# A change to a kernel

A Trainium2 kernel in raw Bass. Each change is traced through the code before it is run; then its result is given, and at the end why.

## The inputs

The reference program's inputs, by name, type and shape:

~~~text
x: float32 [16, 64, 256]
ctx_768: float32 [16, 1024, 192]
L0_xattn_Wq: float32 [256, 256]
L0_xattn_bq: float32 [256]
L0_xattn_Wk: float32 [256, 192]
L0_xattn_bk: float32 [256]
L0_xattn_Wv: float32 [256, 192]
L0_xattn_bv: float32 [256]
L0_attn_w_qkv: float32 [256, 768]
L0_attn_ln_w: float32 [256]
L0_attn_w_proj: float32 [256, 256]
L0_ffn_gate_w: float32 [8, 256]
L0_ffn_w1: float32 [8, 256, 704]
L0_ffn_w2: float32 [8, 704, 256]
L0_ffn_w3: float32 [8, 256, 704]
L0_ffn_sw1: float32 [256, 384]
L0_ffn_sw2: float32 [384, 256]
L0_ffn_sw3: float32 [256, 384]
L1_xattn_Wq: float32 [256, 256]
L1_xattn_bq: float32 [256]
L1_xattn_Wkv: float32 [512, 192]
L1_xattn_bkv: float32 [512]
L1_xattn_Wo: float32 [256, 256]
L1_xattn_bo: float32 [256]
L1_attn_attention_mask: int32 [4, 512]
L1_attn_ln_attn_g: float32 [256]
L1_attn_ln_attn_b: float32 [256]
L1_attn_Wq: float32 [256, 256]
L1_attn_bq: float32 [256]
L1_attn_Wk: float32 [256, 256]
L1_attn_bk: float32 [256]
L1_attn_Wv: float32 [256, 256]
L1_attn_bv: float32 [256]
L1_attn_ln_conv_g: float32 [256]
L1_attn_ln_conv_b: float32 [256]
L1_attn_conv_w: float32 [256, 64, 4]
L1_attn_conv_b: float32 [256]
L1_attn_ln_boom_g: float32 [256]
L1_attn_ln_boom_b: float32 [256]
L1_attn_Wb: float32 [1024, 256]
L1_attn_bb: float32 [1024]
L1_attn_Wu: float32 [256, 1024]
L1_attn_bu: float32 [256]
L1_ffn_router_W: float32 [256, 8]
L1_ffn_router_b: float32 [8]
L1_ffn_W1: float32 [8, 256, 1024]
L1_ffn_b1: float32 [8, 1024]
L1_ffn_W2: float32 [8, 1024, 256]
L1_ffn_b2: float32 [8, 256]
L2_xattn_Wq: float32 [256, 512]
L2_xattn_Wk: float32 [192, 512]
L2_xattn_Wv: float32 [192, 512]
L2_xattn_Wo: float32 [512, 256]
L2_xattn_bo: float32 [256]
L2_attn_theta_log: float32 [128]
L2_attn_nu_log: float32 [128]
L2_attn_gamma_log: float32 [128]
L2_attn_B_re: float32 [128, 256]
L2_attn_B_im: float32 [128, 256]
L2_attn_C_re: float32 [256, 128]
L2_attn_C_im: float32 [256, 128]
L2_attn_D: float32 [256]
L2_ffn_Wg: float32 [256, 8]
L2_ffn_bg: float32 [8]
L2_ffn_W1: float32 [8, 256, 1024]
L2_ffn_W2: float32 [8, 256, 1024]
L2_ffn_W3: float32 [8, 1024, 256]
L3_xattn_Wq: float32 [256, 512]
L3_xattn_Wk: float32 [192, 512]
L3_xattn_Wv: float32 [192, 512]
L3_xattn_Wo: float32 [512, 256]
L3_xattn_bo: float32 [256]
L3_attn_in_proj_w: float32 [256, 1024]
L3_attn_conv_w: float32 [512, 1, 3]
L3_attn_conv_b: float32 [512]
L3_attn_x_proj_w: float32 [512, 544]
L3_attn_dt_proj_w: float32 [512, 512]
L3_attn_dt_proj_b: float32 [512]
L3_attn_out_proj_w: float32 [512, 256]
L3_attn_A_log: float32 [512, 16]
L3_attn_D_param: float32 [512]
L3_ffn_k0: bool [512, 1024]
L3_ffn_k1: bool [1024, 1024]
L3_ffn_k2: bool [1024, 256]
L3_ffn_s0: float32 []
L3_ffn_s1: float32 []
L3_ffn_s2: float32 []
~~~

## The kernel

This version passes the check below. Parts that the changes do not touch are left out, as marked.

~~~python
import concourse.bass as bass
from concourse import mybir
from contextlib import ExitStack
F32 = mybir.dt.float32
F32R = mybir.dt.float32r
U8 = mybir.dt.uint8
I32 = mybir.dt.int32
ALU = mybir.AluOpType
ACT = mybir.ActivationFunctionType
AX = mybir.AxisListType
P = 128
B, S, D = 16, 64, 256
T = B * S
NT = T // P
DC = D // P
SK, CC = 1024, 192
C1 = CC - P
KT = SK // P
HALF = 512
# ... lines 20 to 68 left out
        self.block, self.ended, self.all_before = chip.block, chip.stage_ended, 5 * before
# ... lines 70 to 77 left out
        def _(pe):
            self.begin(pe, "tensor")
            body(pe)
            pe.drain()
            pe.sem_inc(self.ended, 1)
    def vector(self, body):
        @self.block.vector
        def _(dve):
            self.begin(dve, "vector")
            body(dve)
            dve.drain()
            dve.sem_inc(self.ended, 1)
    def scalar(self, body):
        @self.block.scalar
        def _(act):
            self.begin(act, "scalar")
            body(act)
            act.drain()
            act.sem_inc(self.ended, 1)
    def gpsimd(self, body):
        @self.block.gpsimd
        def _(pool):
            self.begin(pool, "gpsimd")
            body(pool)
            pool.sem_inc(self.ended, 1)
    def sync(self, body):
        @self.block.sync
        def _(sync):
            self.begin(sync, "sync")
            body(sync)
            sync.drain()
            sync.sem_inc(self.ended, 1)
# ... lines 110 to 118 left out
        self.chip, self.nc = chip, chip.nc
# ... lines 120 to 133 left out
        self.chip.names = n = self.chip.names + 1
        return self.stack.enter_context(self.nc.sbuf_tensor(f"buf{n}", list(shape), dtype))
    def psum(self, *shape):
        self.chip.names = n = self.chip.names + 1
# ... lines 138 to 157 left out
    def __init__(self, chip, st, src, twice=False, ahead=False):
        self.src, self.twice, self.n, self.ahead = src, twice, chip.norm, ahead
        self.measured, self.rooted = st.sems(2)
        self.raw = st.sbuf(P, NT, 6)
    def tile(self, dve, j):
        n = self.n
        if self.ahead and j == NT - 1:
            return
        dve.bn_stats(self.raw[:, j, :], self.src[:, j, :]).then_inc(self.measured, 1)
        dve.wait_ge(self.measured, 2 * j + 1)
        dve.bn_aggr(n.mv[:, j, :], self.raw[:, j, :]).then_inc(self.measured, 1)
# ... lines 169 to 196 left out
class Ahead:
    def __init__(self, chip, st, statistics, keep, tiles):
        self.chip, self.statistics, self.keep, self.tiles = chip, statistics, keep, tiles
        self.links = 0
        self.rooted, self.inverted, self.normed, self.turned = st.sems(4)
        chip.normed_tiles = tiles
    def normalise(self, pool, tiles):
        n, s, at = self.chip.norm, self.statistics, slice(tiles.start, tiles.stop)
        pool.wait_ge(s.measured, 2 * tiles.stop)
        c = Chain(pool, self.rooted, self.links)
        c.link(pool.tensor_scalar(n.spread[:, at], n.mv[:, at, 1], EPS, None, ALU.add))
        c.link(pool.tensor_tensor(n.rstd[:, at], n.spread[:, at], n.minus_half[:, at], ALU.pow))
        self.links += c.n
        for j in tiles:
            pool.tensor_scalar(self.keep[:, j, :], s.src[:, j, :], n.mv[:, j, 0:1], n.rstd[:, j:j + 1],
                               ALU.subtract, ALU.mult).then_inc(self.normed, 1)
    def wait_normed(self, eng):
        eng.wait_ge(self.normed, self.tiles)
# ... lines 215 to 228 left out
    def turn(self, pe, acc):
        for j in range(HT):
            pe.wait_ge(self.normed, j + 1)
            for c in range(DC):
                ins = pe.transpose(acc(c, j), self.keep[:, j, tile(c)], self.chip.ident[:, :])
        ins.then_inc(self.turned, 1)
    def copy(self, act, acc, dst, gain=None):
        act.wait_ge(self.turned, 1)
        for c in range(DC):
            if gain is None:
                act.copy(dst[:, c, halves(0)], acc(c))
            else:
                act.activation(dst[:, c, halves(0)], acc(c), ACT.Identity, bias=gain[:, 1, c:c + 1], scale=gain[:, 0, c:c + 1])
class FirstHalf:
    def __init__(self, chip, st, statistics, keep, dst, banks):
        self.chip, self.statistics, self.keep, self.dst, self.banks = chip, statistics, keep, dst, banks
        self.scaled, self.by_act, self.by_dve, self.turned = st.sems(4)
        chip.normed_tiles = HT
# ... lines 247 to 266 left out
    def on_scalar(self, act, meanwhile=None):
# ... lines 268 to 272 left out
        def normalise(j):
            act.activation(self.keep[:, j, :], src[:, j, :], ACT.Identity, bias=n.shift[:, j:j + 1], scale=n.rstd[:, j:j + 1]
                           ).then_inc(self.by_act, 1)
# ... lines 276 to 294 left out
        self.chip, self.landed = chip, landed
    def one_tile(self, dve, c, X, j):
        chip, n = self.chip, self.chip.norm
# ... lines 298 to 318 left out
        for x, roots_at, scaled_at, tiles in ((0, 6, 11, (4, 5)), (1, 14, 16, (7,))):
# ... lines 320 to 325 left out
class StepWeights:
# ... lines 327 to 338 left out
    def keep(self, act, banks, out, dram, a):
        act.wait_ge(self.filled, a + 1)
        act.copy(out[:, a, :], banks[a][:, :]).then_inc(self.copied, 1)
# ... lines 342 to 346 left out
class FirstKeys:
    UNITS = 6
# ... lines 349 to 394 left out
    for _ in range(n):
# ... lines 396 to 412 left out
def normed_jobs(chip, src, keep, dst, ident, jobs, loads=(), gain=None, twice=False, sets=(), setup=None, early=None,
# ... lines 414 to 417 left out
    first, chip.normed_tiles = chip.normed_tiles, 0
    late, chip.late = chip.late, None
# ... lines 420 to 425 left out
    with Stage(chip) as st:
# ... lines 427 to 433 left out
        statistics = Statistics(chip, st, stats, ahead=ahead is not None) if stats is not None else None
        next_norm = Ahead(chip, st, statistics, ahead, NT - 1) if ahead is not None else None
        features = Features(first, both, dve_copied, act_copied)
# ... lines 437 to 445 left out
        def turn_rest(pe):
            if first:
                turn_tiles(pe, range(HT, NT))
                if sets:
                    pe.wait_ge(cleared, len(sets))
        features.turn_rest = turn_rest
# ... lines 452 to 455 left out
        turn, counts = [], {"act": 0, "dve": 0}
        for _, _, _, on, _ in jobs:
# ... lines 458 to 465 left out
        def wait_written(pe, i):
            pe.wait_ge(done[jobs[i][3]], turn[i])
        block = st.block()
# ... lines 469 to 473 left out
        def copy_by_act(act, c, h):
            if gain is None:
                return act.copy(to(c, h), source(c, h))
            return act.activation(to(c, h), source(c, h), ACT.Identity, bias=gain[:, 1, c:c + 1], scale=gain[:, 0, c:c + 1])
        @block.sync
        def _(sync):
            st.clear_other_set(sync)
            chip.load_far(sync, loads)
            if also is not None:
                also(sync)
            if "sync" in work:
                work["sync"](sync)
# ... lines 486 to 537 left out
        def _(act):
            def normalise(j):
                act.activation(keep[:, j, :], src[:, j, :], ACT.Identity, bias=shift[:, j:j + 1], scale=rstd[:, j:j + 1]
                               ).then_inc(act_normed, 1)
            if late:
                late.on_scalar(act, last_measured, last_rooted, normalise)
            else:
# ... lines 545 to 547 left out
                for j in by_scalar:
                    normalise(j)
# ... lines 550 to 575 left out
        def _(pe):
# ... lines 577 to 584 left out
            for i, (half, pairs, (r, w), on, write) in enumerate(jobs):
                if i == rest_at:
                    turn_rest(pe)
                if needs and i in needs:
                    if i == min(needs):
                        chip.wait_far(pe)
                    pe.wait_ge(done[jobs[needs[i]][3]], turn[needs[i]])
                if half + 1 > halves_in:
                    halves_in = half + 1
                    features.wait(pe, half)
# ... lines 595 to 608 left out
            def _(pool):
                if "pool" in work:
                    work["pool"](pool)
                if next_norm:
                    next_norm.scale(pool)
def matmul_jobs(chip, jobs, loads, setup=None, nbanks=6, then=None, stats=None, twice=False, ahead=(), also=None, first=None,
                between=None):
    nc = chip.nc
    with Stage(chip) as st:
# ... lines 618 to 621 left out
        turn, counts = [], {"act": 0, "dve": 0}
        for _, _, on, _ in jobs:
            counts[on] += 1
            turn.append(counts[on])
        statistics = Statistics(chip, st, stats, twice=twice) if stats is not None else None
        spare = st.psum(P, HALF)
        block = st.block()
        @block.sync
        def _(sync):
            st.clear_other_set(sync)
            for dst, src in loads[0::2]:
                sync.dma_start(dst, src).then_inc(loaded, 16)
            chip.load_far(sync, ahead)
            if also is not None:
                also(sync)
            chip.wait_far(sync)
        @block.tensor
        def _(pe):
            if loads:
                pe.wait_ge(loaded, 16 * len(loads))
            if setup is not None:
                pe.wait_ge(prepared, 1)
            for n, (pairs, (r, w), on, write) in enumerate(jobs):
                if n >= nbanks:
                    before = jobs[n - nbanks][2]
                    pe.wait_ge(done[before], turn[n - nbanks])
                for k, (lhsT, rhs) in enumerate(pairs):
                    ins = pe.matmul(banks[n % nbanks][rows(r), 0:w], lhsT, rhs, start=(k == 0),
                                    stop=(k == len(pairs) - 1))
                ins.then_inc(filled, 1)
            if statistics:
                idle_products(chip, pe, spare, 4)
        @block.scalar
        def _(act):
            for dst, src in loads[1::2]:
                act.dma_start(dst, src).then_inc(loaded, 16)
            if loads:
                act.wait_ge(loaded, 16 * len(loads))
            if first is not None:
                first(act)
            for n, (pairs, (r, w), on, write) in enumerate(jobs):
                if on == "act":
                    act.wait_ge(filled, n + 1)
                    write(act, banks[n % nbanks][rows(r), 0:w]).then_inc(act_done, 1)
            if "act" in then:
                then["act"](act, done)
            if statistics:
                statistics.root(act)
        @block.vector
        def _(dve):
# ... lines 672 to 678 left out
            for n, (pairs, (r, w), on, write) in enumerate(jobs):
# ... lines 680 to 682 left out
                if statistics:
                    dve.wait_ge(dve_done, turn[n])
# ... lines 685 to 693 left out
            def _(pool):
                then["pool"](pool, done)
def rows(r):
    return r if isinstance(r, slice) else slice(0, r)
def copy_out(dst):
    def write(eng, acc):
        return eng.copy(dst, acc) if is_scalar_engine(eng) else eng.tensor_copy(dst, acc)
# ... lines 701 to 710 left out
        self.chip = chip
# ... lines 712 to 720 left out
        chip, par = self.chip, self.par
# ... lines 722 to 766 left out
def lru(chip, X, xn, xnT, ident, w, front, ahead):
# ... lines 768 to 770 left out
    with ExitStack() as es:
# ... lines 772 to 782 left out
        def recurrence(st, turned, banks, features, act_steps, statistics, next_norm):
# ... lines 784 to 790 left out
            def on_pe(pe):
                for h in range(2):
                    features.wait(pe, h)
                    for n, wt in enumerate((Bre, Bim)):
# ... lines 795 to 798 left out
                        if h == 0 and n == 0:
                            features.turn_rest(pe)
# ... lines 801 to 897 left out
        chip.names = n = chip.names + 1
        return es.enter_context(chip.nc.sbuf_tensor(f"buf{n}", list(shape), dtype))
    return sb
def tile(j):
    return slice(j * P, (j + 1) * P)
# ... lines 903 to 905 left out
def binary_mlp(chip, X, xn, xnT, ident, w, front, ahead):
# ... lines 907 to 909 left out
    with ExitStack() as es:
# ... lines 911 to 920 left out
        def mlp(st, turned, banks, features, act_steps, statistics, next_norm):
# ... lines 922 to 932 left out
            def on_pe(pe):
                for g in range(4):
                    h = g // 2
                    if g % 2 == 0:
                        features.wait(pe, h)
# ... lines 938 to 1039 left out
def conv_pool_mlp(chip, X, xn, xnT, ident, w, front, ahead):
# ... lines 1041 to 1044 left out
    with ExitStack() as es:
# ... lines 1046 to 1051 left out
        with ExitStack() as inner:
# ... lines 1053 to 1059 left out
            def convolved(st, turned, banks, features, act_steps, statistics, next_norm):
                biased, filled, summed = st.sems(3)
                def on_pe(pe):
                    for j in range(NT):
                        if j % 4 == 0:
                            features.wait(pe, j // 4)
# ... lines 1066 to 1091 left out
        def pooled(st, turned, banks, features, act_steps, statistics, next_norm):
# ... lines 1093 to 1097 left out
            def on_pe(pe):
                def project(j):
                    x = j % 2
                    if j < 2:
                        features.wait(pe, j)
# ... lines 1103 to 1106 left out
                    if j == 0:
                        features.turn_rest(pe)
# ... lines 1109 to 1124 left out
                for i in range(NT + 2):
                    if i < NT:
                        project(i)
                    if i == NT:
                        pe.wait_ge(evicted, 2 * NT - 2)
                        next_norm.turn(pe, lambda c, j: turned[c][0][:, tile(j)])
# ... lines 1131 to 1172 left out
            def on_act(act):
                for j in range(NT - 2):
                    next_norm.root(act, j)
                next_norm.copy(act, lambda c: turned[c][0][:, :], aT, gains[:, 2])
# ... lines 1177 to 1180 left out
        normed_jobs(chip, H, xn, aT, ident, [], gain=gains[:, 1], stats=H, ahead=xn, own=pooled,
                    then={"act": lambda act, done: work["act"](act)})
# ... lines 1183 to 1189 left out
        def add_bias(st, turned, banks, features, act_steps, statistics, next_norm):
            return {"pool": lambda pool: pool.tensor_tensor(X[:, :, :], X[:, :, :], bu[:, :].unsqueeze(1).broadcast_to([P, NT, D]), ALU.add
                                                                ).then_inc(chip.last_bias_added, 1)}
        normed_jobs(chip, H, xn, aT, ident, jobs, gain=gains[:, 2], rest_at=2, own=add_bias)
# ... lines 1194 to 1202 left out
        matmul_jobs(chip, jobs, [], stats=X, ahead=ahead)
# ... lines 1204 to 1212 left out
def gate_products(chip, X, xn, xnT, ident, gate, gate_bias, logits, loads):
    QUARTERS, ROOM = 4, 32
    TOKENS = T // QUARTERS
    def by_quarters(st, turned, banks, features, act_steps, statistics, next_norm):
# ... lines 1217 to 1219 left out
        def on_pool(pool):
            pool.memset(wide[:, :, :], 0.0).then_inc(widened, 1)
            pool.wait_ge(widened, 1)
            pool.tensor_copy(wide[:, :, 0:E], gate).then_inc(widened, 1)
        def on_tensor(pe):
            pe.wait_ge(widened, 2)
            for h in range(2):
                features.wait(pe, h)
                for k in range(DC):
                    for q in range(2 * h, 2 * h + 2):
                        ins = pe.matmul(sums[q * ROOM:q * ROOM + ROOM, :], wide[:, k, :], xnT[:, k, q * TOKENS:(q + 1) * TOKENS],
                                        start=(k == 0), stop=(k == DC - 1))
            ins.then_inc(filled, 1)
            pe.wait_ge(flattened, 1)
# ... lines 1234 to 1247 left out
    normed_jobs(chip, X, xn, xnT, ident, [], loads=loads, both=True, own=by_quarters)
# ... lines 1249 to 1315 left out
TILES = 26
# ... lines 1317 to 1322 left out
def routed_experts(chip, X, xn, xnT, ident, logits, K, tables, width, gated, loads_of, ahead, shared=None, step=None, first_kv=None):
# ... lines 1324 to 1331 left out
    with ExitStack() as es:
        sb = buffers(chip, es)
        choice = Choice(sb, logits, K)
        tiles, base, grid = sb(P, E), sb(P, E), sb(P, TILES * E)
# ... lines 1336 to 1341 left out
        def place(c, dve, pos, count):
# ... lines 1343 to 1346 left out
            c.link(dve.tensor_reduce(tiles[:, :], g, AX.X, ALU.add))
            c.link(dve.tensor_tensor(g, lower[:, :].rearrange("p (a b) -> p a b", b=E),
                                     tiles[:, :].unsqueeze(1).broadcast_to(square), ALU.mult))
# ... lines 1350 to 1352 left out
        def tabulate(c, dve):
            g = grid[:, :].rearrange("p (a b) -> p a b", b=E)
            wide = [P, TILES, E]
            c.link(dve.scalar_tensor_tensor(out=base[:, :], in0=tiles[:, :], scalar=float(P), in1=base[:, :],
# ... lines 1357 to 1365 left out
        with Stage(chip) as st:
# ... lines 1367 to 1385 left out
            steps, ranked, numbered, placed, tabled, shifted, exp_done = st.sems(7)
# ... lines 1387 to 1397 left out
            statistics = Statistics(chip, st, X, ahead=True)
# ... lines 1399 to 1577 left out
            def _(act):
                def take_out(n, x):
                    act.wait_ge(turned, n + 1)
                    wait_past(act, up_filled, (n - 1) * M)
                    act.copy(taken[x][:, :, :], acc_turn[:, :, :]).then_inc(taken_ready, 1)
# ... lines 1583 to 1589 left out
                act.wait_ge(shifted, 1)
# ... lines 1591 to 1597 left out
                for i in rounds(act, count):
                    for x in range(2):
# ... lines 1600 to 1614 left out
                        if gated:
                            act.wait_ge(down_filled, n + 1)
                            wait_past(act, written[x], i * 16)
                            act.copy(given[x][:, :], acc_down[x][:, :]).then_inc(given_ready, 1)
# ... lines 1619 to 1637 left out
            def _(dve):
# ... lines 1639 to 1652 left out
                choice.shift(dve).then_inc(shifted, 1)
# ... lines 1654 to 1734 left out
        routed_experts(chip, X, xn, xnT, ident, logits, 2, tables, HID, True, loads_of, ahead, (s1, s3, s2, hid_s), first_kv=chip.first_kv)
# ... lines 1736 to 1751 left out
        routed_experts(chip, X, xn, xnT, ident, logits, 1, tables, 1024, False, loads_of, ahead, step=chip.step_parts)
# ... lines 1753 to 1758 left out
        self.chip, self.w = chip, w
# ... lines 1760 to 1766 left out
def capacity_experts(chip, X, xn, xnT, ident, w, front, ahead):
# ... lines 1768 to 1775 left out
    with ExitStack() as es:
# ... lines 1777 to 1817 left out
        with Stage(chip) as st:
# ... lines 1819 to 1834 left out
            (turned, taken_ready, up_filled, silu_done, hid_ready, down_filled, out_ready, turned_back, given_ready,
             added, steps, ranked, numbered, placed, found, shifted, exp_done) = st.sems(17)
# ... lines 1837 to 1839 left out
            statistics = Statistics(chip, st, X, ahead=True)
# ... lines 1841 to 1983 left out
            def _(act):
                def take_out(e):
# ... lines 1986 to 1988 left out
                    act.copy(taken[e % 2][:, :, :], acc_turn[:, :, 0:CAP]).then_inc(taken_ready, 1)
# ... lines 1990 to 1994 left out
                act.wait_ge(shifted, 1)
                choice.exponent(act).then_inc(exp_done, 1)
                take_out(0)
                for e in range(E):
# ... lines 1999 to 2011 left out
                    act.copy(out[:, :, :], acc_down[:, :, 0:CAP]).then_inc(out_ready, 1)
                next_norm.on_scalar(act)
            @block.vector
            def _(dve):
# ... lines 2016 to 2053 left out
                choice.shift(dve).then_inc(shifted, 1)
# ... lines 2055 to 2091 left out
def one_head_xattn(chip, X, xn, xnT, ident, w, front, ahead):
# ... lines 2093 to 2095 left out
    with ExitStack() as es:
# ... lines 2097 to 2139 left out
        with Stage(chip) as st:
# ... lines 2141 to 2145 left out
            acc_s = [st.psum(P, SK) for _ in range(2)]
# ... lines 2147 to 2154 left out
            first_features = acc_s[0].rearrange("p (c t) -> p c t", c=DC)
            block = st.block()
            @block.sync
            def _(sync):
                st.clear_other_set(sync)
                load_pairs(3)(sync)
                for p in range(RING, PAIRS):
                    if p != TURNED:
                        sync.wait_ge(scored, p - RING + 1)
                        load_keys(sync, p)
                    sync.wait_ge(mixed_filled, p - RING + 1)
                    load_context(sync, p)
                chip.load_far(sync, ahead)
                chip.wait_far(sync)
# ... lines 2169 to 2179 left out
            def _(pe):
# ... lines 2181 to 2221 left out
                def turn(p):
                    pe.wait_ge(exp_done, p + 1)
                    if p:
                        pe.wait_ge(turned_copied, p)
                    for k in range(KT):
                        ins = pe.transpose(acc_t[:, k, :], probs[p % 2][:, tile(k)], ident[:, :])
                    ins.then_inc(turned, 1)
# ... lines 2229 to 2264 left out
            def _(pool):
                chip.phases.table(pool)
                pool.wait_ge(chip.context_in[TURNED % RING], 32 * (TURNED // RING) + 32)
                for x in range(2):
                    pool.tensor_copy(rest[x][:, :, :].rearrange("p k (h c) -> p h k c", h=2),
                                     ctx[TURNED % RING][x][:, :, P:CC].rearrange("p (h k) c -> p h k c", h=2)).then_inc(rest_ready, 1)
                next_norm.normalise(pool, range(0, HT))
                next_norm.normalise(pool, range(HT, next_norm.tiles))
            @block.scalar
            def _(act):
# ... lines 2275 to 2281 left out
                def keep_mixed(p):
# ... lines 2283 to 2286 left out
                    act.copy(m1[0:C1, :], acc_m1).then_inc(mixed_copied, 1)
# ... lines 2288 to 2298 left out
            def _(dve):
                def largest(p):
                    v = slice(p, p + 1)
                    dve.wait_ge(scored, p + 1)
                    dve.tensor_reduce(negmax[:, v], acc_s[p % 2][:, :], AX.X, ALU.max, negate=True).then_inc(max_ready, 1)
# ... lines 2304 to 2340 left out
        self.chip = chip
# ... lines 2342 to 2374 left out
def load_tokens(chip, X, ident, w, load_first, load_later, weights):
    with Stage(chip) as st:
# ... lines 2377 to 2381 left out
        spare = st.psum(P, HALF)
        statistics = Statistics(chip, st, X)
        block = st.block()
        @block.vector
        def _(dve):
            dve.memset(chip.norm.eps[:, :], EPS).then_inc(eps_set, 1)
            dve.memset(chip.norm.minus_half[:, :], -0.5)
            dve.memset(chip.zeros[:, :], 0.0).then_inc(zeroed, 1)
            for j in range(NT):
                if j % 2 == 0:
                    dve.wait_ge(x_in[j // 2], 16)
                statistics.tile(dve, j)
            weights.spread_biases(dve, spread)
            statistics.close(dve)
            weights.keep(dve, acc_whole, acc_row, acc_bias, filled)
        @block.scalar
        def _(act):
            for to, source in chip.phases.loads:
                act.dma_start(to, source).then_inc(phases_in, 16)
            act.wait_ge(phases_in, 16 * len(chip.phases.loads))
            chip.phases.exponents(act)
            act.wait_ge(eps_set, 1)
            statistics.root(act)
        @block.gpsimd
        def _(pool):
            chip.phases.angle(pool)
        @block.tensor
        def _(pe):
            pe.wait_ge(zeroed, 1)
            pe.wait_ge(ident_in, 16)
            idle_products(chip, pe, spare, 2)
            weights.products(pe, acc_whole, acc_row, acc_bias, spread, filled)
        @block.sync
        def _(sync):
            st.clear_other_set(sync)
            for n in range(4):
                sync.dma_start(X[:, 2 * n:2 * n + 2, :], w["x"][:, 2 * n:2 * n + 2, :]).then_inc(x_in[n], 16)
            sync.dma_start(ident[:, :], w["identity"]).then_inc(ident_in, 16)
            for to, source in chip.first_loads + weights.loads(w):
                sync.dma_start(to, source).then_inc(chip.query_weights_in, 16)
            load_first(sync)
            load_later(sync)
            sync.wait_ge(zeroed, 1)
            sync.wait_ge(ident_in, 16)
            chip.wait_far(sync)
def attend_eight(chip, X, xn, xnT, q0, q1, Wv0, Wv1, Wo, bias, first, first_scores, w, ident, ahead):
# ... lines 2428 to 2430 left out
    ROWS = 2 * P
    TURN_AT, SPREAD_AT = 5, 7
    with Stage(chip) as st:
# ... lines 2434 to 2440 left out
        acc_s = st.psum(P, KT, ROWS)
# ... lines 2442 to 2445 left out
        spare = acc_v.rearrange("p i t -> p (i t)")
# ... lines 2447 to 2450 left out
        statistics = Statistics(chip, st, X, ahead=True)
        next_norm = Ahead(chip, st, statistics, xn, NT - 1)
        first_features = acc_s[:, 0:KT // 2, :].rearrange("p (c n) r -> p c (n r)", c=DC)
        block = st.block()
# ... lines 2455 to 2457 left out
        def _(sync):
            st.clear_other_set(sync)
            chip.load_far(sync, ahead)
            for b in range(1, B):
                x = b % 2
                if b >= 2:
                    sync.wait_ge(scored, 4 * b - 4)
                sync.dma_start(ct0[x][:, :], w["ctxT"][b, 0:P]).then_inc(keys_in[x], 16)
                for h in range(2):
                    sync.dma_start(ct1[x][h * C1:h * C1 + C1, :], w["ctxT"][b, P:CC, halves(h)]
                                   ).then_inc(keys_in[x], 16)
                if b >= 2:
                    sync.wait_ge(mixed, 2 * b - 2)
                sync.dma_start(ctx[x][:, :, :], w["ctx"][b]).then_inc(ctx_in[x], 16)
            chip.wait_far(sync)
# ... lines 2473 to 2495 left out
        def _(pe):
            def scores(p):
# ... lines 2498 to 2502 left out
                for n in range(2):
                    pe.wait_ge(shifted, 2 * p - 1 + n)
# ... lines 2505 to 2583 left out
            for p in range(PAIRS + 3):
# ... lines 2585 to 2592 left out
                if p == PAIRS:
                    pe.wait_ge(shifted, 2 * PAIRS - 1)
# ... lines 2595 to 2609 left out
        def _(act):
            def copy_top(p):
                act.wait_ge(top_spread, p + 1)
                if p:
                    act.wait_ge(shifted, 2 * p)
                act.copy(most_all[:, :], acc_tops[:, 2:4, :].rearrange("p u r -> p (u r)")).then_inc(spread_copied, 1)
            def exponent(p, n):
                t = probsT[p % 2][:, 4 * n:4 * n + 4, :]
                act.wait_ge(shifted, 2 * p + n + 1)
# ... lines 2619 to 2645 left out
        def _(dve):
# ... lines 2647 to 2655 left out
            def shift(p):
# ... lines 2657 to 2660 left out
                for n in range(2):
                    dve.tensor_tensor(probsT[p % 2][:, 4 * n:4 * n + 4, :], acc_s[:, 4 * n:4 * n + 4, :],
                                      most_all[:, :].unsqueeze(1).broadcast_to([P, 4, ROWS]), ALU.subtract
                                      ).then_inc(shifted, 1)
# ... lines 2665 to 2679 left out
            for p in range(PAIRS + 3):
                if p == 0:
# ... lines 2682 to 2684 left out
                    dve.sem_inc(shifted, 2)
# ... lines 2686 to 2697 left out
class FirstScores:
    SCORES_AT, FIND_AT, TURN_AT, TOP_AT, SPREAD_AT, SHIFT_AT, FREE_AT = 14, 15, 16, 17, 18, 19, 22
    def __init__(self, chip, sb, ident, ct0, ct1, q0, q1):
        self.chip, self.ident, self.ct0, self.ct1, self.q0, self.q1 = chip, ident, ct0, ct1, q0, q1
# ... lines 2702 to 2708 left out
        self.acc_s = scores
# ... lines 2710 to 2713 left out
        self.before = [None] * 6 + [0, 1, 2, 3, None, None, 4, 5]
# ... lines 2715 to 2761 left out
    def copy_top(self, act, done):
        act.wait_ge(self.top_spread, 1)
        act.copy(self.most_all[:, :], self.acc_tops[:, 2:4, :].rearrange("p u r -> p (u r)")).then_inc(self.spread_copied, 1)
# ... lines 2765 to 2832 left out
def sixteen_head_xattn(chip, X, xn, xnT, ident, w, front, ahead):
# ... lines 2834 to 2838 left out
    UNITS = 4
    HT = KT // 2
    with ExitStack() as es:
# ... lines 2842 to 2875 left out
        with Stage(chip) as st:
# ... lines 2877 to 2886 left out
            acc_s = [st.psum(P, HALF) for _ in range(UNITS)]
# ... lines 2888 to 2902 left out
            def _(sync):
                st.clear_other_set(sync)
                chip.load_far(sync, ahead)
                for b in range(2, B):
                    x = b % 2
                    sync.wait_ge(kv_filled, after_first(2 * PER_BATCH * (b - 1)))
                    sync.dma_start(ct0[x][:, :], w["ctxT"][b, 0:P]).then_inc(ctx_in[x], 16)
                    for g in range(2):
                        sync.dma_start(ct1[x][g * C1:g * C1 + C1, :], w["ctxT"][b, P:CC]).then_inc(ctx_in[x], 16)
                chip.wait_far(sync)
# ... lines 2913 to 2937 left out
            def _(pe):
# ... lines 2939 to 2971 left out
                def turn(s, i):
                    pe.wait_ge(exp_done, UNITS * s + i + 1)
                    if i >= 2:
                        pe.wait_ge(copied_by_dve, 3 * s + i - 1)
                    elif s and i == 1:
                        pe.wait_ge(copied_by_act, s)
                    elif s:
                        pe.wait_ge(copied_by_dve, 3 * s)
                    for k in range(HT):
                        ins = pe.transpose(acc_t[i % 2][:, k, :], probs[s % 2][:, i, tile(k)], ident[:, :])
                    ins.then_inc(turned, 1)
# ... lines 2983 to 3011 left out
                for s in range(STEPS + 3):
# ... lines 3013 to 3017 left out
                    if 1 <= s <= STEPS:
                        turn(s - 1, 0)
                        turn(s - 1, 1)
# ... lines 3021 to 3026 left out
                    if 1 <= s <= STEPS:
                        turn(s - 1, 2)
                        turn(s - 1, 3)
                idle_products(chip, pe, acc_s[0], 6)
            @block.scalar
            def _(act):
                def project_out(n):
# ... lines 3034 to 3040 left out
                    else:
                        if j == 0 and b >= 3:
                            act.wait_ge(mixed, PER_BATCH * (b - 2))
                        act.copy(v[b % 3][:, 2 * j:2 * j + 2, :], bank(n).rearrange("p (k d) -> p k d", k=2)
                                 ).then_inc(kv_ready, 1)
                def exponent(s, i):
# ... lines 3047 to 3050 left out
                    act.activation(probs[s % 2][:, i, :], acc_s[i][:, :], ACT.Exp, bias=negmax[:, x, h, i:i + 1],
# ... lines 3052 to 3057 left out
                def keep_last(s):
# ... lines 3059 to 3061 left out
                    act.copy(probsT[:, s % 2, 3, :, :], acc_t[1][:, :, :]).then_inc(copied_by_act, 1)
# ... lines 3063 to 3075 left out
            def _(dve):
                def largest(s, i):
                    dve.wait_ge(scored, UNITS * s + i + 1)
                    dve.tensor_reduce(negmax[:, s // 2 % 2, s % 2, i:i + 1], acc_s[i][:, :], AX.X, ALU.max, negate=True
# ... lines 3080 to 3136 left out
def selective_scan(chip, X, xn, xnT, ident, w, front, ahead):
# ... lines 3138 to 3140 left out
    with ExitStack() as es:
# ... lines 3142 to 3153 left out
        with ExitStack() as inner:
# ... lines 3155 to 3160 left out
            def prepared_by_halves(st, turned, banks, features, act_steps, statistics, next_norm):
# ... lines 3162 to 3185 left out
                def on_pe(pe):
# ... lines 3187 to 3220 left out
                    def turn(q):
                        h, r = q // 2, q % 2
                        pe.wait_ge(du_ready, q + 1)
                        if q == 0:
                            pe.wait_ge(rows_ready, 1)
                        if q >= 2:
                            pe.wait_ge(copied, q - 1)
                        for y in range(2):
                            for j in range(4):
                                ins = pe.transpose(pairs[r][y][:, tile(j)], du[:, 2 * r + y, tile(4 * h + j)], ident[:, :])
                        ins.then_inc(turned_back, 1)
                    for m in range(C):
                        from_features(m, m, 0)
                        if m == 1:
                            features.turn_rest(pe)
                    features.wait(pe, 1)
# ... lines 3237 to 3251 left out
                    turn(0)
                    step(1, 2)
                    turn(1)
                    step(1, 3)
                    turn(2)
                    for i in range(EARLY_GATES, 2 * C - 2):
                        gates(i)
                    turn(3)
                    for i in range(2 * C - 2, 2 * C):
                        gates(i)
                def on_act(act, done):
# ... lines 3263 to 3265 left out
                    def keep_later(m):
                        act.wait_ge(filled, C + m + 1)
                        act.copy(by_batch(m, 1, 1), banks[(C + m) % RING].rearrange("p (b s) -> p b s", s=S)).then_inc(act_kept, 1)
# ... lines 3269 to 3272 left out
                    def keep_rows(h):
                        act.wait_ge(projected, h + 1)
                        act.copy(bc[:, halves(h)], acc_x[h][0:2 * NS, :]).then_inc(rows_kept, 1)
# ... lines 3276 to 3289 left out
                    def keep_turned(q):
                        act.wait_ge(turned_back, q + 1)
                        for y in range(2):
                            ins = act.copy(turned_to(q, y), turned_from(q, y))
# ... lines 3294 to 3323 left out
                    act.copy(brows[:, :, :], acc_rows[:, :, 0:NS]).then_inc(rows_ready, 1)
# ... lines 3325 to 3399 left out
        ROUNDS, UNITS = C // 2 * NS, C * NS
        with Stage(chip) as st:
# ... lines 3402 to 3408 left out
            statistics = Statistics(chip, st, X)
# ... lines 3410 to 3416 left out
            def _(sync):
                st.clear_other_set(sync)
                for m in range(ROUNDS):
                    if m >= 2 and m % 2 == 0:
                        sync.wait_ge(read_by_pool, m)
                    elif m >= 2:
                        sync.wait_ge(read_by_dve, m - 1)
                    sync.dma_start(crow[m % 2][:, :], rows_dram[m % NS:m % NS + 1, :].broadcast_to([P, T])
                                   ).then_inc(rows_in[m % 2], 16)
                    if m == 2:
                        chip.load_far(sync, ahead)
                chip.wait_far(sync)
# ... lines 3429 to 3571 left out
def local_attention(chip, X, xn, xnT, ident, w, W, ahead):
    nc = chip.nc
    DH = 16
    GROUPS = NT
# ... lines 3576 to 3586 left out
    with ExitStack() as es:
# ... lines 3588 to 3592 left out
        with ExitStack() as inner:
# ... lines 3594 to 3601 left out
            with Stage(chip) as st:
# ... lines 3603 to 3611 left out
                def _(sync):
                    st.clear_other_set(sync)
                    chip.load_far(sync, [(Wp[:, :, :], w["w_proj"]), (mask[:, :], w["side"]), (lnw[:, :], w["ln_w"]),
                                         (twice_in[:, :], w["twice"]), (causal_in[:, :, :], w["causal"])])
                @block.gpsimd
                def _(pool):
                    pool.memset(v[:, :, :, DH:2 * DH], 0.0)
                    chip.wait_far(pool)
                    pool.tensor_copy(twice[:, :], twice_in[:, :]).then_inc(chip.mask_ready, 1)
                    pool.tensor_copy(causal[:, :, :], causal_in[:, :, :]).then_inc(chip.mask_ready, 1)
                    for h in range(2):
                        pool.wait_ge(steps, 3 * h + 3)
                        for j in range(HT * h, HT * h + HT):
                            pool.tensor_scalar(qk[:, j, 1, :], qk[:, j, 1, :], std[:, 2 * j + 1:2 * j + 2], None, ALU.mult
                                               ).then_inc(k_scaled, 1)
                @block.tensor
                def _(pe):
# ... lines 3629 to 3635 left out
                    def turn(u):
                        i, c, h = units[u]
                        pe.wait_ge((q_scaled, k_scaled)[i], HT * h + HT)
                        for q in range(HT):
                            ins = pe.transpose(into[u][:, tile(q)], qk[:, HT * h + q, i, tile(c)], ident[:, :])
                        ins.then_inc(unit_turned, 1)
# ... lines 3642 to 3655 left out
                    for u in range(4):
                        turn(u)
# ... lines 3658 to 3668 left out
                    turn(4)
                    pe.wait_ge(dve_kept, 1)
                    turn(5)
                @block.scalar
                def _(act):
                    def copy(j):
                        act.wait_ge(qk_filled, j + 1)
                        act.copy(qk[:, j, :, :].rearrange("p n d -> p (n d)"), pair[j % 2][:, :]).then_inc(qk_copied, 1)
# ... lines 3677 to 3685 left out
                    copy(0)
                    copy(1)
                    act.wait_ge(xn_turned, HT)
                    act.copy(xnT[:, 0, halves(1)], rest[0][:, :]).then_inc(c0_copied, 1)
                    for j in range(2, 5):
                        copy(j)
                    root(0)
                    for j in range(5, NT):
                        copy(j)
# ... lines 3695 to 3766 left out
        with Stage(chip) as st:
            probs = [st.sbuf(P, 2, DC, 2, 2, S) for _ in range(3)]
            probsT = [st.sbuf(P, 2, 4, P) for _ in range(2)]
            largest, total = ([st.sbuf(P, 16) for _ in range(2)] for _ in range(2))
            mT = [st.sbuf(P, 4, P) for _ in range(2)]
            acc_s = [st.psum(P, 2, 8, S) for _ in range(2)]
# ... lines 3773 to 3782 stand in the diff
            @block.sync
            def _(sync):
                st.clear_other_set(sync)
                for scratch in (chip.sent_rows, chip.done_rows):
                    sync.dma_start(scratch.rearrange("(n p) d -> p n d", p=P),
                                   chip.zeros[:, :].unsqueeze(1).broadcast_to([P, TILES, D])
                                   ).then_inc(chip.rows_cleared, 16)
                slots = E * int(T / E * 1.25)
                sync.dma_start(chip.slots_sent[0:slots].rearrange("(n p) d -> p n d", p=P),
                               chip.zeros[:, :].unsqueeze(1).broadcast_to([P, slots // P, D])
                               ).then_inc(chip.slots_cleared, 16)
                for scratch in (chip.slots_done, chip.slots_early):
                    last = scratch.shape[0] - 1
# ... lines 3796 to 3801 stand in the diff
                    s = acc_s[g % 2]
                    if g == 0:
                        pe.wait_ge(chip.mask_ready, 2)
                    if g >= 2:
                        pe.wait_ge(shifted, g - 1)
# ... lines 3807 to 3819 left out
                def turn(g, x):
                    pe.wait_ge(normed, g + 1)
                    if g or x:
                        pe.wait_ge(turned_copied, 2 * g + x)
                    for y in range(2):
                        for c in range(DC):
                            ins = pe.transpose(acc_t[:, 2 * y + c, :],
                                               probs[g % 3][:, y, c, x, :, :].rearrange("p n s -> p (n s)"), ident[:, :])
                    ins.then_inc(turned, 1)
# ... lines 3829 to 3848 left out
                    if g:
                        pe.wait_ge(added, g)
                    for i in range(4):
                        ins = pe.matmul(acc_y[:, 0:D], mT[g % 2][:, i, :], Wp[:, i, :], start=(i == 0), stop=(i == 3))
                    ins.then_inc(y_filled, 1)
# ... lines 3854 to 3859 stand in the diff
                        mix(i - 3)
                    if 0 <= i - 2 < GROUPS:
                        turn(i - 2, 1)
                    if i >= 4:
                        output(i - 4)
                idle_products(chip, pe, spare, 4)
            @block.scalar
            def _(act):
                def exponent(g):
                    act.wait_ge(shifted, g + 1)
                    act.activation(blocks(probs[g % 3]), blocks(probs[g % 3]), ACT.Exp).then_inc(exp_done, 1)
                def keep(g, x):
# ... lines 3872 to 3874 left out
                    act.copy(probsT[g % 2][:, x, :, :], acc_t[:, :, :]).then_inc(turned_copied, 1)
                def keep_mixed(g):
# ... lines 3877 to 3879 left out
                    for n in range(2):
                        ins = act.copy(mT[g % 2][:, 2 * n:2 * n + 2, :],
# ... lines 3882 to 3887 left out
                for i in range(GROUPS + 4):
                    if 0 <= i - 2 < GROUPS:
                        keep(i - 2, 0)
                    if 0 <= i - 3 < GROUPS:
                        keep_mixed(i - 3)
                    if 0 <= i - 2 < GROUPS:
                        keep(i - 2, 1)
                    if i < GROUPS:
# ... lines 3896 to 3901 stand in the diff
                def shift(g):
                    t, m = blocks(probs[g % 3]), largest[g % 2]
                    s = acc_s[g % 2].rearrange("p y i s -> p (y i) s")
                    dve.wait_ge(scored, g + 1)
                    dve.tensor_reduce(m[:, :], s, AX.X, ALU.max).then_inc(max_ready, 1)
# ... lines 3907 to 3909 left out
                    dve.tensor_tensor(t, s, m[:, :].unsqueeze(2).broadcast_to([P, 16, S]), ALU.subtract
                                      ).then_inc(shifted, 1)
                def normalise(g):
                    t, n = blocks(probs[g % 3]), total[g % 2]
                    dve.wait_ge(exp_done, g + 1)
                    dve.tensor_reduce(n[:, :], t, AX.X, ALU.add).then_inc(summed, 1)
                    dve.wait_ge(summed, g + 1)
                    dve.reciprocal(n[:, :], n[:, :]).then_inc(inverted, 1)
                    dve.wait_ge(inverted, g + 1)
                    dve.tensor_tensor(t, t, n[:, :].unsqueeze(2).broadcast_to([P, 16, S]), ALU.mult).then_inc(normed, 1)
# ... lines 3920 to 3924 left out
                for i in range(GROUPS + 4):
                    if i < GROUPS:
                        shift(i)
                    if 0 <= i - 1 < GROUPS:
                        normalise(i - 1)
# ... lines 3930 to 3933 left out
    chip = Chip(nc)
    with ExitStack() as es:
        chip.block = es.enter_context(nc.Block(no_gpsimd_drain=True))
        X = es.enter_context(nc.sbuf_tensor("x_tokens", [P, NT, D], F32))
        xn = es.enter_context(nc.sbuf_tensor("xn_tokens", [P, NT, D], F32))
        xnT = es.enter_context(nc.sbuf_tensor("xn_features", [P, DC, T], F32))
        ident = es.enter_context(nc.sbuf_tensor("identity", [P, P], F32))
        zeros = chip.zeros = es.enter_context(nc.sbuf_tensor("zeros", [P, D], F32))
        chip.sent_rows = nc.dram_tensor("rows_sent", [TILES * P, D], F32, kind="Internal").ap()
        chip.done_rows = nc.dram_tensor("rows_done", [TILES * P, D], F32, kind="Internal").ap()
        slots = E * int(T / E * 1.25)
        chip.slots_sent = nc.dram_tensor("slots_sent", [slots + E * T, D], F32, kind="Internal").ap()
        chip.slots_done = nc.dram_tensor("slots_done", [slots - slots // E + 1, D], F32, kind="Internal").ap()
        chip.slots_early = nc.dram_tensor("slots_early", [slots - 2 * (slots // E) + 1, D], F32, kind="Internal").ap()
        chip.chosen_rows = nc.dram_tensor("chosen_rows", [P, NT], F32, kind="Internal").ap()
        chip.sent, chip.done = (r.rearrange("(n p) d -> n p d", p=P) for r in (chip.sent_rows, chip.done_rows))
        chip.norm = Norm(buffers(chip, es))
        chip.late_rows = es.enter_context(nc.sbuf_tensor("late_rows", [P, HT, D], F32))
        chip.row_int = es.enter_context(nc.sbuf_tensor("row_int", [P, 2, NT], I32))
        chip.late_scale = es.enter_context(nc.sbuf_tensor("late_scale", [P, HT], F32))
        chip.phases = Phases(chip, buffers(chip, es), w)
        chip.front = es.enter_context(nc.sbuf_tensor("first_weights", [P, FRONT], F32))
# ... lines 3956 to 3959 left out
        chip.first_loads = fronts[0][1]
        chip.ident = ident
        chip.out = out
        chip.step_weights = nc.dram_tensor("step_weights", [P, 4, HALF], F32, kind="Internal").ap()
# ... lines 3964 to 4127 left out
~~~

## The check

Each version is built for the chip and then run in the instruction-level simulator with its race detector on. The run must end, and the outputs must be finite and agree with the reference within bounds. A version can fail by a data race, a semaphore race, a deadlock, NaN or inf, wrong values, a read of memory that it has not written, or a refusal by the build. The simulator fills memory that was never written with NaN and refuses most reads of bytes that still belong to an earlier tile.

## Change 1, to the kernel above

~~~diff
--- before.py
+++ after.py
@@ -3773,10 +3773,12 @@
             acc_t = st.psum(P, 4, P)
             acc_m = late
             acc_y = st.psum(P, HALF)
-            spare = acc_s[0].rearrange("p y i s -> p (y i s)")
+            spare = acc_s[1].rearrange("p y i s -> p (y i s)")
             (scored, max_ready, shifted, exp_done, summed, inverted, normed, turned, turned_copied, mixed, mixed_copied,
              y_filled, added, late_kept) = st.sems(14)
-            statistics = Statistics(chip, st, X)
+            statistics = Statistics(chip, st, X, ahead=True)
+            next_norm = Ahead(chip, st, statistics, xn, NT - 1)
+            first_features = acc_s[0].rearrange("p y i s -> p y (i s)")
             block = st.block()
             def blocks(t):
                 return t.rearrange("p y c b n s -> p (y c b n) s")
@@ -3796,6 +3798,10 @@
                     sync.dma_start(scratch[last:last + 1], chip.zeros[0:1, :]).then_inc(chip.slots_cleared, 16)
                 chip.load_far(sync, ahead)
                 chip.wait_far(sync)
+            @block.gpsimd
+            def _(pool):
+                for j in range(next_norm.tiles):
+                    next_norm.normalise(pool, range(j, j + 1))
             @block.tensor
             def _(pe):
                 def scores(g):
@@ -3854,6 +3860,9 @@
                 for i in range(GROUPS + 4):
                     if i < GROUPS:
                         scores(i)
+                    if i == GROUPS + 2:
+                        pe.wait_ge(shifted, GROUPS - 1)
+                        next_norm.turn(pe, lambda c, j: first_features[:, c, tile(j)])
                     if 0 <= i - 2 < GROUPS:
                         turn(i - 2, 0)
                     if 0 <= i - 3 < GROUPS:
@@ -3896,6 +3905,8 @@
                         exponent(i)
                     if i < DC:
                         keep_late(i)
+                next_norm.copy(act, lambda c: first_features[:, c, :], xnT)
+                next_norm.wait_normed(act)
                 statistics.root(act)
             @block.vector
             def _(dve):
~~~

### Trace

**Step 1. Hunks in order.**
- Declarations: `spare` moves from `acc_s[0]` to `acc_s[1]`. `Statistics` gets `ahead=True`. `Ahead` adds four semaphores, sets `chip.normed_tiles = 7`, and takes `xn` as `keep`. `first_features` is a view of `acc_s[0]`.
- Pool: a new body calls `normalise` for seven ranges of one tile each.
- Tensor: at `i == GROUPS + 2` there is a wait on `shifted`, then `next_norm.turn` into `acc_s[0]`.
- Scalar: after the loop, `next_norm.copy` into `xnT` and `wait_normed` stand in front of `statistics.root`.

**Step 2. Shapes and banks.** `acc_s[x]` is `[P, 2, 8, 64]` fp32, so 1024 words or 4096 bytes: two banks. The view `"p y i s -> p y (i s)"` gives `[P, 2, 512]`, with `c` choosing the bank. The global `HT` is 4, which agrees with `range(HT, NT)` elsewhere, so `tile(j)` for j = 0..3 covers columns 0..511. Each transpose is 128 by 128 and stays within one bank. The copy writes `dst[:, c, halves(0)]`, 512 columns. No PSUM is added. The SBUF growth is at most small statistics tiles, and `raw` existed already.

**Step 3. Is `acc_s[0]` free when PE turns into it?** GROUPS is 8. Group 6 is the last even group and uses `acc_s[6 % 2]`, the first buffer. `shift(g)` performs the maximum and then the subtraction from `s`, and the latter carries `.then_inc(shifted, 1)`. After group 6 `shifted` is 7. The new wait is `pe.wait_ge(shifted, GROUPS - 1)`, which is 7. The maximum also precedes, since the subtraction consumes it and increments follow on the same vector queue. Group 7 may still be in flight, but it reads `acc_s[1]`, two other banks. The Trainium skill's PSUM page warns of collisions per bank and quadrant; these are different banks. No collision arises from the new transposes.

**Step 4. Does `spare` now collide?** `idle_products(chip, pe, spare, 4)` writes `acc_s[1]` after the loop. Group 7's reader is `shift(7)`. PE executed `turn(7, 0)` at i = 9, whose first line waits `normed >= 8`; DVE's normalising of group 7 follows `exp_done >= 8`, and ACT's `exponent(7)` follows `shifted >= 8`. So the last read is complete before the idle products. Had `spare` stayed on `acc_s[0]`, ACT's copy of the turned features would have met it; the move keeps them in separate banks.

**Step 5. Pool, first trip, j = 0.** `normalise(pool, range(0, 1))` makes `at = slice(0, 1)` and waits `measured >= 2`. `Statistics.tile` gives two increments per tile, with a wait at `2 * j + 1` between them, so 2 means the aggregate of tile 0 has landed. Operands are `[P, 1]` slices of `spread`, `mv`, `minus_half` and `rstd`, all in SBUF, legal for GpSimd. `minus_half` is written in `load_tokens`, an earlier stage. The chain makes two links, and `self.links` becomes 2. Then tile 0 of `X` goes to `xn` and `normed` is 1.

**Step 6. Middle and last trips.** At j = 3 the wait is `measured >= 8`, the chain base is 6, and `normed` becomes 4. At j = 6 the wait is 14, the base is 12, and `normed` becomes 7. With `ahead=True`, tile 7 returns early, so `measured` reaches exactly 14 from `tile`. The 7 in `range(next_norm.tiles)` matches. The body of `Chain` is not printed, but its base argument is used over more than one call in `one_head_xattn`, with the same running count.

**Step 7. Does Pool race with DVE?** DVE writes `mv[:, j]` for later tiles while Pool reads an earlier column: disjoint bytes. The update of `X[:, j]` must be complete before `bn_stats` reads it; the DVE lines that do this are left out. Given that, `measured` also orders Pool's read of `X[:, j]`. Each GpSimd core consumes only its own partitions here, so the skill's warning about consecutive Pool instructions crossing cores does not apply.

**Step 8. Could PE's new wait deadlock?** At i = 10, PE needs `normed >= 4`, hence the residual of tile 3. `output(3)` was issued at i = 7. All scores and turns up to group 7 were issued by i = 9, with `mix(6)` and `output(5)`. In-order DVE work up to the addition of tile 3 needs nothing later from the printed dependencies. Pool waits on DVE only. PE then issues `mix(7)` and `output(6)`, and at i = 11 `output(7)`. No cycle is visible.

**Step 9. ACT tail.** ACT leaves its loop after its `keep_mixed(7)` at i = 10, needing PE's `mix(7)`, which is issued after the turn. `copy` waits `turned >= 1`; that increment sits on the last transpose, and PE transposes complete in order. Then `wait_normed` waits for 7, which needs `output(6)`; PE reaches it without depending on ACT's tail. `statistics.root(act)` comes last, so any scratch it overwrites in `norm` is past Pool's reads.

**Step 10. Pool's stage end.** `gpsimd` does `pool.sem_inc(self.ended, 1)` with no drain. Could the next stage read `xn` before the last Pool write lands? ACT waits `normed >= 7` before its own drain and `ended` increment, and a stage starts on all of them (`5 * before`). The seventh `normed` increment is attached to the last Pool instruction, so the write is complete.

**Step 11. Other users of `xn` and `xnT`.** The printed lines of this stage read neither: PE uses `probs`, `mT`, `Wp`; ACT uses `probsT` and `late`. The operands inside `scores`, `mix` and `keep_late` are left out, so an alias there cannot be excluded. The printed previous stage reads `xn` and writes `xnT`, and has ended before.

**Step 12. The next stage.** `first, chip.normed_tiles = chip.normed_tiles, 0` receives 7. `turn_rest` transposes tiles 4 to 7 from `xn`, and the first half is already in `xnT`. Tile 7 must be measured and normalised by the unprinted bodies of `close` and `root` or by the consumer. `attend_eight` sets up the same pair with `NT - 1`. Which layer follows local attention is not printed.

**Step 13. Weighing.** No fault was met. The riskiest new access is the transposes into `acc_s[0]`, closed by `pe.wait_ge(shifted, GROUPS - 1)`; the undrained Pool writes are closed by `next_norm.wait_normed(act)`. The remaining doubt lies in unprinted readers of `xn` or `xnT` and in the follower's handling of tile 7. The forecast is that the version passes.

Verdict before the run: it passes the check (chance of passing: 80 in 100).

### Result

The version deadlocked.

~~~text
DeadlockException: Deadlock detected!
simulate(): machine quiescent with 9 timeline(s) still parked — deadlock:
  The program has branches, so an instruction said to be still to come may never run.
  Core 0: PE is stuck at I-2404 (EventSemaphore, just before kernel.py:1230): stage_1_31 (Sem167) is 0 and must be >= 1. SP I-17080 (DMACopy, kernel.py:1861) would add 16, but comes 358 instructions after I-2425, where SP is stuck; 136 more instructions would add to it.
  Core 0: ACT is stuck at I-2391 (TensorCopy, kernel.py:476): stage_1_32 (Sem168) is 0 and must be >= 4. SP I-17074 (DMACopy, kernel.py:1861) would add 16, but comes 354 instructions after I-2425, where SP is stuck; 101 more instructions would add to it.
  Core 0: PL is stuck at I-2612 (EventSemaphore, just before kernel.py:1474): stage_ended (Sem172) is 27 and must be >= 30. ACT I-2392 (Drain, just before kernel.py:1588) would add 1, but comes 1 instruction after I-2391, where ACT is stuck; 97 more instructions would add to it.
  Core 0: SP is stuck at I-2425 (EventSemaphore, just before kernel.py:149): stage_ended (Sem172) is 27 and must be >= 30. PL I-2713 (EventSemaphore, just after kernel.py:1485) would add 1, but comes 66 instructions after I-2612, where PL is stuck; 97 more instructions would add to it.
  Core 0: DVE is stuck at I-2376 (TensorCopy, kernel.py:513
~~~

## Trying a fix

PE stands just before line 1230, counted as `pe.matmul` in `gate_products`: `features.wait(pe, h)` needs stage_1_31 at 1. ACT stands at line 476, `copy_by_act`, needing stage_1_32 at 4, likely the turned tiles. DVE's entry is cut at line 513. The 27 is five ended stages times 5 plus two engines; Pool and SP wait for 30.

`Ahead(chip, st, statistics, xn, NT - 1)` makes the next `normed_jobs` see `first` as 7. Its second half is then transposed only through `turn_rest`. `jobs` is empty here, so `rest_at` never calls it, and `on_tensor` does not either. The copies lack transposes and PE lacks the copies.

PE must call `turn_rest` before `features.wait(pe, 1)`. A place after first-half products and before the wait for the second half matches `lru` and `pooled`.

~~~diff
--- before.py
+++ after.py
@@ -1230,4 +1230,6 @@
                         ins = pe.matmul(sums[q * ROOM:q * ROOM + ROOM, :], wide[:, k, :], xnT[:, k, q * TOKENS:(q + 1) * TOKENS],
                                         start=(k == 0), stop=(k == DC - 1))
+                if h == 0:
+                    features.turn_rest(pe)
             ins.then_inc(filled, 1)
             pe.wait_ge(flattened, 1)
~~~

PE now transposes tiles 4 to 7 between the two halves, so the copies and then `features.wait(pe, 1)` can finish. Without `first` the call does nothing. The h = 0 accumulations are closed by then, and no semaphore or space is added. The risks are that the unprinted `sums` shares a bank with the second half's turned tiles, or that another unprinted follower of local attention also omits the call. A pass is likely. Chance of passing: 84 in 100.

The patched version passed the check.

The run confirms that the missing call was the fault. The patched version was not run on a chip. The patch cures the fault: the transposes of tiles 4 to 7 are now issued, and all of change 1 stays. The bodies of `Features.wait` and `turn_tiles` and the waits of the copies are left out, so the roles of stage_1_31 and stage_1_32 are inferred from where the engines stand. The message does not give `h`. The pass shows that PE stood at `h = 1`, since the patch adds nothing before the wait at `h = 0`. The doubt over the bank of `sums` brought no failure here. Another place to call `turn_rest` is before the first-half products, a placement this run did not test.

## Why change 1 failed

A consumer that receives a nonzero `first` has to call `features.turn_rest` itself when no job does. The rule comes from the code of `normed_jobs`. Before the change local attention built no `Ahead`, so `first` was likely 0 there and nothing was left to finish. A chip would hang as well (not run): the debugging page of the Trainium skill lists unsatisfiable semaphore waits as a cause of hangs.

The trace in hindsight. Step 12 went wrong. It said "`turn_rest` transposes tiles 4 to 7 from `xn`", taking for granted that every follower calls it, and then set the follower aside as not printed. Step 13 carried the error on: of the follower's part it left only "the follower's handling of tile 7" in doubt, while the transposes of all of tiles 4 to 7 were missing.

The code offered a check that did not need the layer order: go through the printed consumers. `recurrence` calls `features.turn_rest(pe)` at `h == 0 and n == 0`, `pooled` at `j == 0`, and `prepared_by_halves` after `m == 1`. `on_tensor` in `gate_products` is printed from its first wait through both halves without such a call.

Step 8 found no cycle and step 10 found the stage end ordered. Both hold for their own stage, which ended. The hang lies one stage later, beyond where the wait analysis was carried, and in the patched version that stage ends too.

To carry over. When a change makes a stage hand over a partly finished result through shared state such as `chip.normed_tiles`, check that every consumer that can follow runs the step that finishes it (in `normed_jobs`, `features.turn_rest`), itself or through its jobs, before it waits on the remainder, above all a consumer with an empty job list.
